# A change to a kernel

A Trainium2 kernel in raw Bass. Each change is traced through the code before it is run; then its result is given, and at the end why.

## The inputs

From the reference program:

~~~python
kernel_name = 'mk_cond_resid_d4_seqx_r4_804f51'
~~~

The reference program's inputs, by name, type and shape:

~~~text
x: float32 [128, 64, 1024]
itok_B_0_15: int32 [128]
itok_B_78_3631: int32 [128]
itok_B_1_7: int32 [128]
itok_B_8_3872: int32 [128]
L0_cond_weights: float32 [16, 64, 64]
L1_cond_log_dt: float32 [64]
L1_cond_C: float32 [64, 64, 2]
L1_cond_log_A_real: float32 [64, 64]
L1_cond_A_imag: float32 [64, 64]
L1_cond_D: float32 [64]
L2_cond_weight: float32 [1024, 1024]
L2_cond_bias: float32 [1024]
L2_cond_lora_a_weights: float32 [8, 16, 1024]
L2_cond_lora_b_weights: float32 [8, 1024, 16]
L2_cond_scaling_factors: float32 [8]
L3_cond_log_dt: float32 [64]
L3_cond_C: float32 [64, 64, 2]
L3_cond_log_A_real: float32 [64, 64]
L3_cond_A_imag: float32 [64, 64]
L3_cond_D: float32 [64]
~~~

## The kernel

This version passes the check below. Parts that the changes do not touch are left out, as marked.

~~~python
import math
from contextlib import ExitStack
import concourse.bass as bass
from concourse import mybir
ALU = mybir.AluOpType
ACT = mybir.ActivationFunctionType
F32 = mybir.dt.float32
F16 = mybir.dt.float16
I32 = mybir.dt.int32
U8 = mybir.dt.uint8
P = 128
B, C, T = 128, 64, 1024
NBLK = T // P
NID, NADAPT, RANK = 16, 8, 16
XS, WS = 32.0, 64.0
FS = XS * WS
PAIRS = B // 2
NXIN = 4
GPAIRS = 2
NF = 4
BF = B // NF
HALF = T // 2
STEPS = 16
# ... lines 24 to 27 left out
HW = 2 * B
NG = C // HG
TB = 16
CHUNK = TB * TB
NCH = T // CHUNK
TL = TB + 1
CH = 2 * C // NBLK
NLEFT, NRIGHT = 2, 2
LEFT = HG * TL
TAB = NLEFT * LEFT + NRIGHT * HG * TB + 2 * HG
# ... lines 38 to 45 left out
def at_least(engine, semaphore, value):
    if not (isinstance(value, int) and value <= 0):
        engine.wait_ge(semaphore, value)
def build(nc, x, ids0, len1, ids2, len3, w0, ssm1, ssm3, w2, bias2, lora_a, lora_b, lora_s, out):
    with ExitStack() as ctx:
        def sem(name):
            return ctx.enter_context(nc.semaphore(name))
        def sb(name, shape, dt):
            return ctx.enter_context(nc.sbuf_tensor(name, shape, dt))
        x1_dram = nc.dram_tensor("x1_scratch", [NBLK, NF, P, C, BF], F32).ap()
        krow_t = nc.dram_tensor("krow_scratch", [2, C, 2, KROW], F16)
# ... lines 57 to 59 left out
        ps = ctx.enter_context(nc.psum_tensor("ps", [P, 8, 512], F32))
        ident = sb("ident", [P, P], F32)
        w2t = sb("w2t", [P, NQ, 4, 2, NQ, P], F16)
        at = sb("at", [P, 2, NBLK, P], F16)
        bt = sb("bt", [P, 2, T], F16)
        adapter_scale = sb("adapter_scale", [P, B], F32)
        biasx = sb("biasx", [P, NBLK], F32)
        mask1 = sb("mask1", [P, NBLK, B], U8)
# ... lines 68 to 92 left out
        lowl = part_of(gbuf, 35, 1, F16)
        slot_c = part_of(gbuf, 36, 4, F16).rearrange("p (n s k o) -> p n s k o", n=2, s=2, k=NQ)
        w_slot = [w2t[:, 0:2, 3], w2t[:, 2:4, 3], slot_c]
        lowd = sb("lowd", [P, 2 * HW], F16)
        lowdh, lowdl = lowd[:, 0:HW], lowd[:, HW:2 * HW]
        khl = sb("khl", [P, 2 * CHUNK], F16)
        kh, kl = khl[:, 0:CHUNK], khl[:, CHUNK:2 * CHUNK]
        small = sb("small", [P, 64], F32)
        steps = sb("steps", [P, TB + TL], F32)
        d_row = sb("d_row", [TB, 2 * C], F32)
        arena = sb("arena", [P, 120 * 256], F32)
        def area(at_kb, kb, dt=F32):
            return part_of(arena, at_kb, kb, dt)
# ... lines 106 to 111 stand in the diff
        trowi = area(92, 4, I32)
        ids = area(96, 1.5, I32).rearrange("p (n b) -> p n b", n=3)
        idf = area(97.5, 1.5).rearrange("p (n b) -> p n b", n=3)
        biasn = area(99, 0.5)
        g3 = area(0, 4, F16).rearrange("p (h s t) -> p h s t", h=HG, s=2)
        g1 = area(4, 4, F16).rearrange("p (h s t) -> p h s t", h=HG, s=2)
        g1n = area(8, 4, F16).rearrange("p (h s t) -> p h s t", h=HG, s=2)
        s3l = area(8, 3, F16).rearrange("p (h k b) -> p h k b", h=HG, k=NCH - 1)
        x1_first = [area(at_kb, 8, F16).rearrange("p (h k b) -> p h k b", h=HG, k=NBLK) for at_kb in (16, 24)]
        x1_later = [area(at_kb, 8, F16).rearrange("p (h k b) -> p h k b", h=HG, k=NBLK) for at_kb in (96, 104)]
        x2h = area(32, 8, F16).rearrange("p (h k b) -> p h k b", h=HG, k=NBLK)
        x2l = area(40, 8, F16).rearrange("p (h k b) -> p h k b", h=HG, k=NBLK)
        x3h = area(48, 8, F16).rearrange("p (h k b) -> p h k b", h=HG, k=NBLK)
        v32_later = area(56, 6).rearrange("p (h n t) -> p h n t", h=HG, n=3)
        past = area(62, 8).rearrange("p (s t) -> p s t", s=2)
        m32_late = area(62, 4).rearrange("p (h t) -> p h t", h=HG)
        u32_late = area(66, 4).rearrange("p (h t) -> p h t", h=HG)
        m32_ahead = area(16, 4).rearrange("p (h t) -> p h t", h=HG)
        u32_ahead = area(12, 4).rearrange("p (h t) -> p h t", h=HG)
# ... lines 131 to 135 left out
        uh = area(70, 2, F16)
        ul = area(72, 2, F16)
        s3h = area(70, 3, F16).rearrange("p (h k b) -> p h k b", h=HG, k=NCH - 1)
        vd1 = area(74, 6, F16).rearrange("p (s h n t) -> p s h n t", s=2, h=HG, n=3)
        ut1 = area(80, 4, F16).rearrange("p (s m n) -> p s m n", s=2, m=2 * HG)
        tabs = [area(84 + 2 * v, 2) for v in range(2)]
        x3l = area(88, 8, F16).rearrange("p (h k b) -> p h k b", h=HG, k=NBLK)
        outt = area(96, 16).rearrange("p (h t) -> p h t", h=HG)
        x3part = [area(12 + 2 * n, 2) if n < 2 else area(112 + 2 * (n - 2), 2) for n in range(6)]
        tt_of = [area(16 + 4 * n, 4, F16).rearrange("p (s k f h b) -> p s k f h b", s=2, k=NQ, f=NF, h=2) for n in range(4)]
        x3t = area(112, 8, F16).rearrange("p (q s k t) -> p q s k t", q=2, s=2, k=NBLK)
# ... lines 147 to 166 left out
        onehot = sb("onehot", [NID, B], F32)
        zrow = sb("zrow", [P, P], F32)
        twin = sb("twin", [P, C], F32)
        consts_loaded = sem("consts_loaded")
        bias_loaded = sem("bias_loaded")
        iota_done = sem("iota_done")
        ids_loaded = sem("ids_loaded")
        w0_loaded = sem("w0_loaded")
        ssm_loaded = sem("ssm_loaded")
# ... lines 176 to 179 left out
        params_turned = sem("params_turned")
        turned_copied = sem("turned_copied")
        angles_ready = sem("angles_ready")
        sines_ready = sem("sines_ready")
        table_angles = sem("table_angles")
        table_sines = sem("table_sines")
        tables_ready = sem("tables_ready")
        k_summed = sem("k_summed")
        k_scaled = sem("k_scaled")
        d_added = sem("d_added")
        k_hi = sem("k_hi")
        k_split = sem("k_split")
        krow_stored = sem("krow_stored")
# ... lines 193 to 201 stand in the diff
        x1_kept = sem("x1_kept")
        x1_kept_last = sem("x1_kept_last")
        ids0_loaded = sem("ids0_loaded")
        x1_stored = [[sem(f"x1_stored{k}{part}") for part in range(NPART)] for k in range(2)]
        lrow_loaded = [sem(f"lrow_loaded{r}") for r in range(2)]
        wrow_loaded = sem("wrow_loaded")
        lora_ready = sem("lora_ready")
        w_rows = sem("w_rows")
        w_stored = sem("w_stored")
        w_loaded = [sem(f"w_loaded{n}") for n in range(3)]
        t_made = sem("t_made")
        t_hi = sem("t_hi")
        t_lo = sem("t_lo")
# ... lines 215 to 268 left out
        x_pairs = x.rearrange("(n q) c t -> (q c) n t", q=2)
# ... lines 270 to 279 left out
        def turned_tiles(n):
            tiles = ps[:, 6:8, :].rearrange("p q (m o) -> p (q m) o", m=4)
            return tiles.rearrange("p m o -> p o m") if n == LOT_B else tiles
        def lot_pieces(n, part):
            if n == LOT_B:
                return [(bt[:, part, :].rearrange("p (o j) -> p o j", j=NBLK), turned_tiles(n), WS)]
            if n == LOT_A:
                return [(at[:, part, :, :], turned_tiles(n), WS)]
            q, kind = lot_kind(n)
            if kind < 2:
                return [(stage[:, :, part, :], ps[:, 6:8, :], WS)]
            return [(w2t[:, q, 0:2, part], ps[:, 6:8, :].rearrange("p a (k o) -> p a k o", k=NQ), WS),
                    (w2t[:, q, 2, part], ps[:, 5, :].rearrange("p (k o) -> p k o", k=NQ), -WS)]
        def t_region(n):
            h0, k0 = T_AT[n]
            return x1_flat[:, k0 * NF:(k0 + NQ) * NF, h0:h0 + 2, :].rearrange("p m h b -> p m (h b)")
        def t_part(n, part):
# ... lines 297 to 302 stand in the diff
        def is_first(v, g):
            return v == 0 and isinstance(g, int) and g == 0
        def table_home(v, g):
            return v32_first if is_first(v, g) else v32_later
        def base_home(v, g):
            return u32_first if is_first(v, g) else u32_ahead if made_ahead(v, g) else u32_late
        def tab_home(v, g):
            return tab_first if is_first(v, g) else tabs[v]
        def made_ahead(v, g):
            return v == 0 and not (isinstance(g, int) and g < 2)
        LAST_ORDER = (2, 3, 0, 1)
        eye = zrow[:, 0:P // 2].bitcast(F16)
        def out_row(g, n):
# ... lines 316 to 327 left out
            return tab[r][:, :, n * LEFT:(n + 1) * LEFT].rearrange("p q (r a) -> p q r a", a=TL)
        def right_slot(r, n):
            at0 = NLEFT * LEFT + n * HG * TB
            return tab[r][:, :, at0:at0 + HG * TB].rearrange("p q (r j) -> p q r j", j=TB)
        def four(tile):
            return tile.rearrange("p (q r a) -> p q r a", q=HG, r=HG)
        def made(v, g):
            if v == 0:
                return 2 * g - 1 if isinstance(g, int) and g else (0 if isinstance(g, int) else 2 * g - 1)
            return 2 * NG - 1 if isinstance(g, int) and g == NG - 1 else 2 * g + 2
        def param_block(n):
            at0 = 1024 + n * P if n < 5 else 768
            return prm[:, at0:at0 + P]
# ... lines 341 to 356 stand in the diff
                th, f = unit_of(i, half)
                sp.dma_start(x1_dram[NPART * th + part, f, :, HG:C, :].rearrange("p d b -> p (d b)"),
                             xq[:, half, part, HG:C].rearrange("p d b -> p (d b)")).then_inc(x1_stored[half][part], 16)
            def stage0(i, first):
                for m in range(2 * STEPS):
                    if m % 2 == 0:
                        load_x(i, m // 2)
            def load_g(v, g):
                src = bass.AP(krow_t, (HG * g) * (2 * KROW) + v * (C * 2 * KROW), [[1, P], [2 * KROW, HG], [KROW, 2], [1, CHUNK]])
                to = g1n_first if is_first(v, g) else (g1n, g3)[v].rearrange("p h s t -> p (h s) t")
                if is_first(v, g):
                    src = bass.AP(krow_t, 0, [[1, P], [4 * KROW, 2], [KROW, 4], [1, CHUNK]])
                    for q in range(2):
                        sp.dma_start(to[:, q], src[:, q]).then_inc(g1_loaded, 8 * 2)
                else:
                    sp.dma_start((g1n, g3)[v], src).then_inc((g1_loaded, g3_loaded)[v], 16)
            def load_tab(v, g, n):
                cols = (slice(0, NLEFT * LEFT), slice(NLEFT * LEFT, TAB))[n]
                sp.dma_start(tab_home(v, g)[:, cols], tab_dram[bass.ds(NG * v + g, 1)].rearrange("o p n -> (o p) n")[:, cols]).then_inc(
                    tab_loaded[v], 16)
            def load_x1(g, h, k0):
                rows = slice(k0 * NF, (k0 + NQ) * NF)
                src = x1_dram.rearrange("k f p d b -> p (k f) d b")[:, rows, bass.ds(HG * g + h, 2)]
                sp.dma_start(x1_flat[:, rows, h:h + 2].rearrange("p m h b -> p m (h b)"),
                             src.rearrange("p m d b -> p m (d b)")).then_inc(x1_loaded[h // 2], 16)
            def wait_u(v, g):
                sp.wait_ge(u_lo, made(v, g) + 1)
            def turn_u(v, g):
                for part, uu in enumerate((uh, ul)):
                    sp.dma_start_transpose(ut[v][:, part], uu).then_inc(u_turned[v], 16)
# ... lines 387 to 389 left out
            sp.wait_ge(tab_stored[0], 16)
            sp.wait_ge(w2_turned, LOT_W + 3 * 3)
            for n in range(2):
                load_tab(0, 0, n)
            sp.wait_ge(krow_stored, 16 + 32)
            load_g(0, 0)
            stage0(NBLK // 2 - 1, False)
            sp.wait_ge(x1_stored[0][NPART - 1], 16 * NBLK // 2)
# ... lines 398 to 401 left out
            sp.wait_ge(krow_stored, 16 + 32 * (NBLK // 2 + 1))
            sp.wait_ge(tab_stored[0], 16 * (NBLK // 4 + 1))
# ... lines 404 to 406 left out
            sp.wait_ge(v_lo, 1)
            for n in range(2):
                load_tab(0, 1, n)
            for part in range(NPART):
                sp.wait_ge(x1_stored[1][part], 16 * NBLK // 2)
            def turn_x3(g, h):
                for part, xx in enumerate((x3h, x3l)):
                    sp.dma_start_transpose(x3t[:, h % 2, part], xx[:, h].rearrange("p k b -> p (k b)")).then_inc(x3_turned[h], 16)
            def load_part(g, n):
                h0, k0 = T_AT[n]
                sp.wait_ge(t_lo, 4 * (g - 1) + n + 1)
# ... lines 418 to 420 left out
            def body(g, more1, more2):
# ... lines 422 to 429 left out
                sp.wait_ge(x3_lo, NBLK * (g + 1))
# ... lines 431 to 434 left out
                for h in range(2, HG if more1 else 2):
                    sp.wait_ge(past_ready, HG * g + h - 1)
# ... lines 437 to 439 left out
                for n in range(HG):
                    h = out_row(g, n)
                    sp.wait_ge(c3_past, HG * g + n + 1)
                    sp.dma_start(out[:, bass.ds(HG * g + h, 1), :].rearrange("b o t -> b (o t)"), outt[:, h]).then_inc(out_stored[h], 16)
# ... lines 444 to 448 left out
                if isinstance(g, int) and g == 0:
                    sp.wait_ge(krow_stored, 16 + 32 * NBLK)
                    for r in range(2):
                        sp.wait_ge(tab_stored[r], 16 * NBLK // 2)
                if more1:
                    sp.wait_ge(c3_summed, HG * (g + 1))
                    load_g(1, g + 1)
            body(0, True, True)
            with sp.Fori(1, NG - 2) as g:
                body(g, True, True)
            body(NG - 2, True, False)
            body(NG - 1, False, False)
            for h in range(HG):
                sp.wait_ge(out_stored[h], 16 * NG)
# ... lines 463 to 468 stand in the diff
            pool.wait_ge(iota_done, 4)
            nc.gpsimd.affine_select(out=ident[:, :], in_=ident[:, :], compare_op=ALU.not_equal, fill=1.0, base=0,
                                    pattern=[[-1, P]], channel_multiplier=1).then_inc(iota_done, 1)
# ... lines 472 to 478 stand in the diff
                return tab[:, at0:at0 + LEFT].rearrange("p (h a) -> p h a", a=TL)
            def left_of(tab, n):
                t = left_row(tab, n)
                return t[:, :, 0:TB].rearrange("p h (a o) -> p h a o", o=1).to_broadcast([P, HG, TB, TB])
            def right_of(tab, n):
                at0 = NLEFT * LEFT + n * HG * TB
                t = tab[:, at0:at0 + HG * TB]
                return t.rearrange("p (h o j) -> p h o j", h=HG, o=1).to_broadcast([P, HG, TB, TB])
            def make_tables(v, g):
                n = made(v, g)
                pool.wait_ge(tab_loaded[v], 32 * (g + 1))
                if v == 1:
                    at_least(pool, c3_past, HG * g)
# ... lines 492 to 499 left out
                at_least(pool, v_made, 2 * n)
                re, im = [tab_now[:, TAB - (2 - k) * HG:TAB - (1 - k) * HG].rearrange("p (h o) -> p h o", o=1).to_broadcast([P, HG, TL])
# ... lines 502 to 514 left out
                at_least(pool, u_lo, n)
# ... lines 516 to 520 left out
                at_least(pool, v_lo, n)
# ... lines 522 to 524 left out
                decay = tab_now[:, 0:2 * LEFT].rearrange("p (s h a) -> p h s a", s=2, a=TL)[:, :, :, TB:TL].to_broadcast([P, HG, 2, C])
                eye = twin[:, :].rearrange("p (o s n) -> p o s n", o=1, s=1).to_broadcast([P, HG, 2, C])
                d4 = (v32[:, :, 2, :] if v == 0 else v32[:, :, 2, ::-1]).rearrange("p h (s n) -> p h s n", s=2)
                ptt(d4, eye, decay, ALU.mult).then_inc(v_made, 1)
            def mix_rows(q):
                if q == 0:
                    pool.wait_ge(wrow_loaded, 16 * NBLK)
                rows, low = raw[:, q], slice(0, NQ * P)
                high = slice(NQ * P, T)
# ... lines 534 to 561 left out
            body(0, True)
            with pool.Fori(1, NG - 2) as g:
                body(g, True)
            body(NG - 2, False)
            body(NG - 1, False)
        @block.tensor
        def _(pe):
            pe.wait_ge(w0_ready, 1)
            src = w0n[0:NID, :].rearrange("i (c d) -> i d c", d=C)
            for dgroup in range(8):
                for e in range(8):
                    for q in range(2):
                        mm = nc.tensor.matmul(ps[q * C:(q + 1) * C, dgroup, e * PAIRS:(e + 1) * PAIRS], src[:, 8 * dgroup + e, :],
                                              onehot[:, :].rearrange("i (n q) -> i q n", q=2)[:, q, :], start=True, stop=True)
                mm.then_inc(pick_summed, 1)
            pe.wait_ge(pick_copied, 8)
            def turn_params():
                pe.wait_ge(params_ready, 1)
                nc.tensor.transpose(ps[:, 5, 0:NBLK], biasn[0:NBLK, :], ident[0:NBLK, 0:NBLK])
                for n in range(6):
                    o = ps[:, 4, n * P:(n + 1) * P] if n < 4 else ps[:, 5, (n - 3) * P:(n - 2) * P]
                    mm = nc.tensor.transpose(o, param_block(n), ident[:, :])
                mm.then_inc(params_turned, 1)
            def sum_k(c, bank=4):
                pe.wait_ge(tables_ready, c + 1)
                if isinstance(c, int) and c == 0:
                    pe.wait_ge(turned_copied, 1)
                at_least(pe, k_scaled, c)
                for h in range(CH):
                    mm = nc.tensor.matmul(ps[0:TB, bank, h * TB:(h + 1) * TB], left_k[:, h * TL + 1:h * TL + TL],
                                          turn_r[:, h * TB:(h + 1) * TB], start=True, stop=True)
                mm.then_inc(k_summed, 1)
            def turn_lot(n):
# ... lines 595 to 602 left out
                at_least(pe, w2_hi, n)
                at_least(pe, w2_lo, n)
# ... lines 605 to 609 left out
                    rows = raw[:, q, 0].rearrange("p (m i) -> p m i", m=NBLK)
                for m in range(NBLK):
                    mm = nc.tensor.transpose(ps[:, 6 + m // 4, (m % 4) * P:(m % 4 + 1) * P], rows[:, m], ident[:, :])
                if n >= LOT_W and kind == 2:
                    for m in range(NQ):
                        mm = nc.tensor.transpose(ps[:, 5, m * P:(m + 1) * P],
                                                 raw[:, q, 1].rearrange("p (m i) -> p m i", m=NBLK)[:, NQ + m], ident[:, :])
                mm.then_inc(w2_turned, 1)
            def stage0(i, first):
                for m in range(2 * STEPS):
                    n = 2 * STEPS * i + m
                    s = m % NXH
                    k, step, odd = m // STEPS, m % STEPS // 2, m % 2
# ... lines 623 to 634 stand in the diff
                        continue
                    if first and k == 0:
                        if step == 1:
                            turn_params()
                        if step == 3:
                            turn_lot(LOT_A)
                        if step == 5:
                            turn_lot(LOT_B)
                    else:
                        if step == 2:
                            sum_k(blk - 1)
                        first_lot, second_lot = lots_of(blk)
                        if first_lot is not None and step == 3:
# ... lines 648 to 650 left out
            pe.wait_ge(iota_done, 5)
# ... lines 652 to 654 left out
            pe.wait_ge(s0_even_out, NBLK * STEPS // 2)
            pe.wait_ge(s0_odd_out, NBLK * STEPS // 2)
            g_of = (g1, g3)
            def states(v, g, k):
# ... lines 659 to 669 left out
                if v == 0 and k == 1:
                    at_least(pe, s2_read, NREAD * g)
                hi, lo = x1_parts(g) if v == 0 else (x3h, x3l)
                for h in range(HG):
                    o = ps[:, bank, h * B:(h + 1) * B]
                    for q, (part, xx) in enumerate([(0, hi), (0, lo), (1, hi)]):
                        for blk in range(2):
                            mm = nc.tensor.matmul(o, ut[v][:, part, 2 * h + blk, :], xx[:, h, 2 * k + blk, :],
                                                  start=(h == 0 and q == 0 and blk == 0), stop=(k == 0 and q == 2 and blk == 1),
                                                  skip_group_check=True)
                if k:
# ... lines 681 to 683 left out
                    for h in range(HG):
                        o = ps[:, bank, h * B:(h + 1) * B]
                        for q, (part, ss) in enumerate([(0, 0), (0, 1), (1, 0)]):
                            mm = nc.tensor.matmul(o, vd[v][:, part, h, (2, 0)[v], :], st[v][ss][:, h, k - 1, :], start=False,
                                                  stop=(q == 2), skip_group_check=True)
                mm.then_inc(st_summed[v], 1)
            def near1(g, h):
# ... lines 691 to 703 left out
                elif h < 2:
                    pe.wait_ge(s2_out, NOUT * g if h else NOUT * g - 4)
                    at_least(pe, c3_out, HG * (g - 1))
                else:
                    pe.wait_ge(c1_out, HG * g + h - 1)
                for bank in range(2):
                    for d in range(2):
                        for q, (part, xx) in enumerate([(0, x1h), (0, x1l), (1, x1h)]):
                            o = ps[:, b0 + bank, :].rearrange("p (k b) -> p k b", k=4)
# ... lines 713 to 717 left out
            def far1(g, h):
# ... lines 719 to 721 left out
                for bank in range(2):
                    for d in range(2):
                        for q, (part, ss) in enumerate([(0, 0), (0, 1), (1, 0)]):
                            w = vd[0][:, part, h, d, :]
                            last = d == 1 and q == 2
                            if bank == 0:
                                mm = nc.tensor.matmul(ps[:, b0, (2 + d) * B:(3 + d) * B], w, st[0][ss][:, h, 0, :],
                                                      start=False, stop=last)
                            else:
                                o = ps[:, b0 + 1, :].rearrange("p (k two b) -> p k two b", k=2, two=2)[:, :, d, :]
                                mm = nc.tensor.matmul(o, w, st[0][ss][:, h, 1:3, :], start=False, stop=last)
                mm.then_inc(c1_summed, 1)
            def stage2(g):
# ... lines 735 to 738 left out
                def low_products():
                    for k in range(NBLK):
                        for q, (part, xx) in enumerate(products):
                            mm = nc.tensor.matmul(ps[:, 7, :], at[:, part, k, :], xx[:, :, k, :],
                                                  start=(k == 0 and q == 0), stop=(k == NBLK - 1 and q == 2))
                    mm.then_inc(low_summed, 1)
# ... lines 745 to 754 left out
                def block(bank, p, weight, parts, fresh, done):
                    for n in range(2):
                        for k in range(NQ):
                            for q, (part, xx) in enumerate(parts):
                                last = k == NQ - 1 and q == 2
                                mm = nc.tensor.matmul(ps[:, bank, n * HW:(n + 1) * HW], weight(p, n, part, k), xx[:, :, k],
                                                      start=(fresh and n == 0 and k == 0 and q == 0), stop=(last and done),
                                                      skip_group_check=True)
                    return mm
                def delta(bank, p, row, parts, done):
                    for n in range(2):
                        o = row + 2 * p + n
                        for q, (part, xx) in enumerate(parts):
                            mm = nc.tensor.matmul(ps[:, bank, n * HW:(n + 1) * HW], bt[:, part, o * P:(o + 1) * P], xx,
                                                  start=False, stop=(done and q == 2), skip_group_check=True)
                    return mm
# ... lines 771 to 785 left out
                at_least(pe, c3_out, HG * g)
# ... lines 787 to 824 left out
            def near3(g, n):
# ... lines 826 to 835 left out
                for j in range(NBLK):
                    bank, c0 = b0 + j // 4, j % 4 // 2 * CHUNK
                    w, g0 = (CHUNK, 0) if j % 2 == 0 else (P, P)
                    for xx, parts in ((x3h, (0, 1)), (x3l, (0,))):
                        for part in parts:
                            nc.tensor.matmul(ps[:, bank, c0:c0 + w], xx[:, h, j, :], g3[:, h, part, g0:g0 + w],
                                             start=(j % 4 == 0 and xx is x3h and part == 0), stop=False,
                                             skip_group_check=True)
            def far3(g, n):
# ... lines 845 to 847 left out
                for k in range(NCH - 1):
                    bank, c0 = b0 + (k + 1) // 2, (k + 1) % 2 * CHUNK
                    for ss, parts in ((0, (0, 1)), (1, (0,))):
                        for part in parts:
                            mm = nc.tensor.matmul(ps[:, bank, c0:c0 + CHUNK], st[1][ss][:, h, k, :],
                                                  vd[1][:, part, h, 1:3, :].rearrange("p n t -> p (n t)"), start=False, stop=(ss == 1),
                                                  skip_group_check=True)
                mm.then_inc(c3_summed, 1)
            def turn_past(g, n):
# ... lines 857 to 865 left out
                for j in range(NBLK):
                    for xx in (x3h, x3l):
                        mm = nc.tensor.matmul(ps[:, b0 + j // 4, j % 4 * P:(j % 4 + 1) * P], xx[:, h, j, :], eye,
                                              start=(xx is x3h), stop=(xx is x3l))
                mm.then_inc(past_turned, 1)
# ... lines 871 to 922 left out
        def _(act):
            def load_weights(n):
                act.dma_start(raw[:, n % NQ, n // NQ], w2[n * P:(n + 1) * P, :]).then_inc(wrow_loaded, 16)
            def load_adapters():
                act.dma_start(lrow[LOT_A], lora_a.rearrange("a r i -> (a r) i")).then_inc(lrow_loaded[LOT_A], 16)
                act.dma_start(lora_raw.rearrange("p (a n) -> p a n", a=NADAPT),
                              lora_b.rearrange("a (p m) r -> p a (m r)", m=NBLK)).then_inc(lrow_loaded[LOT_B], 16)
            def store_k(c):
                act.wait_ge(k_split, c + 1)
                rows = krow.rearrange("v h s n -> (v h) s n")[bass.ds(c * CH, CH)]
                for part, half in enumerate((kh, kl)):
                    act.dma_start(rows[:, part, 0:CHUNK].rearrange("h (a b) -> a h b", a=TB),
                                  half[0:TB, :].rearrange("a (h b) -> a h b", h=CH)).then_inc(krow_stored, 16)
# ... lines 936 to 941 stand in the diff
                act.dma_start(prm[rows, 63:64], log_dt.rearrange("(h o) -> h o", o=1)).then_inc(ssm_loaded, 16)
                act.dma_start(prm[rows, 64:128], log_ar).then_inc(ssm_loaded, 16)
                act.dma_start(prm[rows, 128:192], a_imag).then_inc(ssm_loaded, 16)
                act.dma_start(prm[rows, 192:320], cc.rearrange("h n r -> h (n r)")).then_inc(ssm_loaded, 16)
                act.dma_start(prm[0:TB, 320 + v * C:320 + (v + 1) * C], dd.rearrange("(o h) -> o h", o=1).to_broadcast([TB, C])).then_inc(ssm_loaded, 16)
            def load_scale(a):
                act.dma_start(rank_scale[a * RANK:(a + 1) * RANK, :],
                              lora_s[a:a + 1].rearrange("(o a) -> o a", o=1).to_broadcast([RANK, 1])).then_inc(consts_loaded, 16)
            act.dma_start(biasn[0:NBLK, :], bias2.rearrange("(k o) -> k o", k=NBLK)).then_inc(bias_loaded, 16)
# ... lines 951 to 957 stand in the diff
                    nc.scalar.activation(prm[:, 704:832], prm[:, 704:832], ACT.Sin).then_inc(sines_ready, 1)
                    nc.scalar.activation(prm[:, 832:896], prm[:, 512:576], ACT.Tanh, scale=0.5).then_inc(sines_ready, 1)
                act.wait_ge(pick_summed, dgroup + 1)
                for q in range(2):
                    rows = slice(q * C, (q + 1) * C)
                    e = nc.scalar.activation(pick[rows, :, q * C + 8 * dgroup:q * C + 8 * dgroup + 8],
                                             ps[rows, dgroup, :].rearrange("p (e n) -> p n e", e=8), ACT.Copy, scale=FS)
                e.then_inc(pick_copied, 1)
                load_weights(dgroup)
            load_adapters()
            def copy_turned():
                act.wait_ge(params_turned, 1)
                nc.scalar.activation(turned[:, 0:4, :].rearrange("p n r -> p (n r)"), ps[:, 4, :], ACT.Copy).then_inc(turned_copied, 1)
# ... lines 971 to 982 left out
            def scale_k(c, bank=4):
                act.wait_ge(k_summed, c + 1)
                nc.scalar.activation(kf[0:TB, :], ps[0:TB, bank, 0:CH * TB], ACT.Copy, scale=WS).then_inc(k_scaled, 1)
            def lot_hi(n):
                act.wait_ge(w2_turned, n + 1)
                nc.scalar.activation(act_gate, pcol, ACT.Copy)
                if n >= LOT_W and lot_kind(n)[1] < 2:
                    at_least(act, w_stored, 32 * (2 * lot_kind(n)[0] + lot_kind(n)[1]))
# ... lines 991 to 1001 left out
            def copy_even(i, m):
                half, g = m // STEPS, m % STEPS // 2
                if g == 0:
                    for part in range(NPART):
                        at_least(act, x1_stored[half][part], 16 * i)
                    at_least(act, x1_kept, 2 * i + half - 1)
                act.wait_ge(s0_summed, 2 * STEPS * i + m + 1)
                nc.scalar.activation(xq[:, half, 0:2, :, 2 * GPAIRS * g:2 * GPAIRS * (g + 1)],
                                     ps[:, m % NXH, :].rearrange("p (k b d) -> p k d b", k=2, d=C), ACT.Copy).then_inc(s0_even_out, 1)
            def store_x1(i, half, part):
                act.wait_ge(s0_even_out, (2 * i + half + 1) * (STEPS // 2))
                act.wait_ge(s0_odd_out, (2 * i + half + 1) * (STEPS // 2))
                th, f = unit_of(i, half)
                act.dma_start(x1_dram[NPART * th + part, f, :, HG:C, :].rearrange("p d b -> p (d b)"),
                              xq[:, half, part, HG:C].rearrange("p d b -> p (d b)")).then_inc(x1_stored[half][part], 16)
            def stage0(i, first):
                for m in range(2 * STEPS):
                    k, step = m // STEPS, m % STEPS // 2
# ... lines 1020 to 1024 left out
                    elif not first:
                        copy_even(i - 1, 2 * STEPS - 2)
# ... lines 1027 to 1055 left out
            def x1_split_hi(g, h):
# ... lines 1057 to 1059 left out
                else:
                    act.wait_ge(x1_loaded[h // 2], 32 * g)
                    at_least(act, out_stored[h // 2], 16 * (g - 1))
# ... lines 1063 to 1066 left out
            def table_hi(v, g):
                n = made(v, g)
                act.wait_ge(v_made, 2 * n + 2)
                if v == 0:
                    at_least(act, c1_summed, HG * g)
                else:
                    at_least(act, c3_summed, HG * g)
# ... lines 1074 to 1078 left out
            def bases_hi(v, g):
                n = made(v, g)
                act.wait_ge(u_made, n + 1)
                if v == 0:
                    if isinstance(g, int) and g == 1:
                        act.wait_ge(u_turned[0], 32)
                    at_least(act, u_turned[1], 32 * (g - 1))
                    at_least(act, c3_summed, HG * (g - 1))
# ... lines 1087 to 1093 left out
            def state_hi(v, g, k):
# ... lines 1095 to 1097 left out
                nc.scalar.activation(st[v][0][:, :, k, :], ps[:, bank, :].rearrange("p (h b) -> p h b", h=HG), ACT.Copy,
# ... lines 1099 to 1102 left out
            copy_even(NBLK // 2 - 1, 2 * STEPS - 2)
            act.wait_ge(s0_even_out, NBLK * STEPS // 2)
# ... lines 1105 to 1118 left out
            def read_part(g, p, bank, n_sum, row, slot, load=None):
# ... lines 1120 to 1122 left out
                for n in range(2):
                    o = row + 2 * p + n
                    e = nc.scalar.activation(x3part[slot + p][:, n * HW:(n + 1) * HW], ps[:, bank, n * HW:(n + 1) * HW], ACT.Identity,
                                             bias=biasx[:, o:o + 1], scale=XS / FS)
                e.then_inc(s2_read, 1)
            def x3_quarter(xx, h0, row):
                return xx[:, h0:h0 + 2, row:row + 2, :].rearrange("p h k b -> p k h b")
            def split_hi3(g, n, h0, row, slot):
# ... lines 1131 to 1134 left out
                nc.scalar.activation(x3_quarter(x3h, h0, row), x3part[slot].rearrange("p (k h b) -> p k h b", k=2, h=2),
                                     ACT.Copy).then_inc(x3_hi, 1)
            def past_half(g, h):
# ... lines 1138 to 1142 left out
                at_least(act, c3_past, n - 1)
# ... lines 1144 to 1160 left out
            def body(g, more1, more2):
# ... lines 1162 to 1167 left out
                for h in range(HG):
                    at_least(act, x3_turned[h], 32 * g)
                at_least(act, x3_lo, NBLK * g)
# ... lines 1171 to 1174 left out
                at_least(act, past_ready, HG * g)
# ... lines 1176 to 1240 left out
                for n in range(HG):
                    h = out_row(g, n)
                    act.wait_ge(c3_summed, HG * g + n + 1)
                    at_least(act, out_stored[h], 16 * g)
                    nc.scalar.activation(outt[:, h].rearrange("p (m c) -> p m c", m=NCH),
                                         ps[:, 2 * (n % 2):2 * (n % 2) + 2, :].rearrange("p n (q c) -> p (n q) c", q=2)[:, :, ::-1],
# ... lines 1247 to 1254 left out
                        t_split_hi(g + 1, n)
            body(0, True, True)
            with act.Fori(1, NG - 2) as g:
                body(g, True, True)
            body(NG - 2, True, False)
            act.wait_ge(krow_stored, 16 + 32 * NBLK)
            nc.scalar.activation(eye, ident[:, :], ACT.Copy, scale=1.0 / XS).then_inc(eye_ready, 1)
            body(NG - 1, False, False)
        @block.vector
        def _(dve):
            step = [0]
            def link(ins):
                step[0] += 1
# ... lines 1268 to 1283 stand in the diff
            link(nc.vector.tensor_copy(len3f, len3i))
            nc.vector.tensor_copy(steps[:, 0:TB], trow[:, 0:TB])
            nc.vector.tensor_copy(steps[:, TB:TB + TL], trow[:, 0:TL * TB].rearrange("p (l s) -> p l s", s=TB)[:, :, 0])
            for k in range(NBLK):
                ts(mask1[:, k, :], idf[:, 1, :], tcol[:, k:k + 1], None, ALU.is_gt).then_inc(masks_ready, 1)
            ts(past3[:, :], trow[:, :], len3f, None, ALU.is_ge).then_inc(masks_ready, 1)
            def col(n, w=64):
                return prm[:, 64 * n:64 * n + w]
            def exp_exact(dst, src, t1, t2, t3):
                link(ts(t1, src, 1.0 / math.log(2.0), ROUND, ALU.mult, ALU.add))
                link(ts(t1, t1, ROUND, -126.0, ALU.subtract, ALU.max))
                link(stt(t2, t1, -LN2_HI, src, ALU.mult, ALU.add))
                link(stt(t2, t1, -LN2_LO, t2, ALU.mult, ALU.add))
# ... lines 1297 to 1312 left out
            dve.wait_ge(ssm_loaded, 160)
# ... lines 1314 to 1328 left out
            link(ts(quarter_own, pcol, float(C), 0.25, ALU.is_lt, ALU.mult))
            link(ts(quarter_adv, quarter_own, 0.25, None, ALU.add))
            for n, (half, quarter) in enumerate(((half_own, quarter_own), (half_adv, quarter_adv))):
                ts(half[:, 0:1], quarter, 0.5, None, ALU.subtract)
                ts(half[:, 1:2], quarter, 0.5, None, ALU.add)
# ... lines 1334 to 1361 left out
            nc.vector.tensor_copy(param_block(0)[:, 0:C], re)
            nc.vector.tensor_copy(param_block(0)[:, C:2 * C], re)
            nc.vector.tensor_copy(param_block(1)[:, 0:C], col(14))
            nc.vector.tensor_copy(param_block(1)[:, C:2 * C], col(14))
            for n, source in ((2, t[13]), (3, t[14]), (4, t[11]), (5, t[12])):
                ts(param_block(n)[:, 0:C], source, 2.0, None, ALU.mult)
                ts(param_block(n)[:, C:2 * C], source, -2.0, None, ALU.mult)
# ... lines 1369 to 1371 left out
            right_steps = steps[:, 0:TB].rearrange("p (q r a) -> p q r a", q=1, r=1).to_broadcast([P, HG, HG, TB])
            left_steps = steps[:, TB:TB + TL].rearrange("p (q r a) -> p q r a", q=1, r=1).to_broadcast([P, HG, HG, TL])
# ... lines 1374 to 1376 left out
            def param(c, n, w):
                return turned[:, n, bass.ds(c * CH, CH)].rearrange("p (q r o) -> p q r o", q=HG, o=1).to_broadcast([P, HG, HG, w])
            def round_off(tile, angle, quarter, low, high, c, n):
                table_link(ts(tile, angle, quarter, ROUND, ALU.add, ALU.add), c, n)
# ... lines 1381 to 1385 left out
            def right_angles(c, r, i):
                at_least(dve, tab_stored[r], 16 * i)
# ... lines 1388 to 1397 left out
            def combine_a(c, r):
                dve.wait_ge(table_sines, c + 1)
                at_least(dve, k_summed, c)
# ... lines 1401 to 1404 left out
                nc.vector.tensor_copy(four(turn_r)[0:C, :, :, ::-1], right_slot(r, 0)[0:C])
                nc.vector.tensor_copy(four(turn_r)[C:2 * C, :, :, ::-1], right_slot(r, 1)[C:2 * C])
# ... lines 1407 to 1431 left out
            def copy_odd(i, m):
                half, g = m // STEPS, m % STEPS // 2
                if g == 0:
                    for part in range(NPART):
                        at_least(dve, x1_stored[half][part], 16 * i)
                dve.wait_ge(s0_summed, 2 * STEPS * i + m + 1)
                nc.vector.tensor_copy(xq[:, half, 2:4, :, 2 * GPAIRS * g:2 * GPAIRS * (g + 1)],
                                      ps[:, m % NXH, :].rearrange("p (k b d) -> p k d b", k=2, d=C)).then_inc(s0_odd_out, 1)
            def keep_x1(i, half):
                unit = 2 * i + half
                dve.wait_ge(s0_even_out, (unit + 1) * (STEPS // 2))
                dve.wait_ge(s0_odd_out, (unit + 1) * (STEPS // 2))
                th, f = unit_of(i, half)
                k0 = 2 if unit == NBLK - 1 else 0
                kept = ts(x1f[:, NPART * th + k0:NPART * (th + 1), f], xq[:, half, k0:NPART, 0:HG, :], 1.0, None, ALU.mult)
                kept.then_inc(x1_kept, 1)
            def turned_bias():
                dve.wait_ge(params_turned, 1)
                ts(biasx[:, :], ps[:, 5, 0:NBLK], XS, None, ALU.mult)
                ts(turned[:, 4:6, :].rearrange("p n r -> p (n r)"), ps[:, 5, P:3 * P], 1.0, None, ALU.mult)
                dve.wait_ge(turned_copied, 1)
            def stage0(i, first, last=False):
                for m in range(1, 2 * STEPS, 2):
                    k, step = m // STEPS, m % STEPS // 2
# ... lines 1456 to 1458 left out
                    elif not first:
                        copy_odd(i - 1, 2 * STEPS - 1)
# ... lines 1461 to 1493 left out
            def turn_g1(g):
                dve.wait_ge(g1_loaded, 16 * (g + 2))
                at_least(dve, c1_summed, HG * g)
                if isinstance(g, int) and g == 0:
                    dve.wait_ge(g1_loaded, 32)
                    dve.wait_ge(s0_summed, NBLK * STEPS)
# ... lines 1500 to 1514 left out
            def state_lo(v, g, k):
# ... lines 1516 to 1518 left out
                stt(st[v][1][:, :, k, :], ps[:, bank, :].rearrange("p (h b) -> p h b", h=HG), XS / FS, st[v][0][:, :, k, :],
# ... lines 1520 to 1528 left out
            def take_conv1(g, h):
# ... lines 1530 to 1532 left out
                nc.vector.copy_predicated(x1_flat[:, :, h], batch_parts(mask1[:, :, :]),
                                          ps[:, b0:b0 + 2, :].rearrange("p n (m b) -> p (n m) b", b=BF)).then_inc(c1_out, 1)
# ... lines 1535 to 1538 left out
            copy_odd(NBLK // 2 - 1, 2 * STEPS - 1)
# ... lines 1540 to 1580 left out
            def take_turned(g, n):
                b0 = 4 + 2 * (n % 2)
                take_past(g, n, ps[:, b0:b0 + 2, :].rearrange("p n c -> p (n c)"), past_turned, n + 1)
            def body(g, more1, more2):
# ... lines 1585 to 1588 left out
                tt(lowf, ps[:, 7, :].rearrange("p (h b) -> p h b", h=HG),
                   adapter_scale[:, :].rearrange("p (o b) -> p o b", o=1).to_broadcast([P, HG, B]), ALU.mult).then_inc(low_scaled, 1)
# ... lines 1591 to 1598 left out
                for h in range(HG):
                    at_least(dve, x3_turned[h], 32 * g)
# ... lines 1601 to 1604 left out
                def x3_quarter(xx, h0, row):
                    return xx[:, h0:h0 + 2, row:row + 2, :].rearrange("p h k b -> p k h b")
                def add_part(n, bank, slot):
                    dve.wait_ge(s2_summed, NSUM * g + OUT_SUMS[n])
                    dve.wait_ge(s2_read, NREAD * g + 1 + n)
                    stt(x3part[slot], ps[:, bank, :], XS / FS, x3part[slot], ALU.mult, ALU.add).then_inc(s2_out, 1)
                def lo3(n, h0, row, slot):
                    dve.wait_ge(x3_hi, NBLK * g + n + 1)
                    tt(x3_quarter(x3l, h0, row), x3part[slot].rearrange("p (k h b) -> p k h b", k=2, h=2),
                       x3_quarter(x3h, h0, row), ALU.subtract).then_inc(x3_lo, 1)
# ... lines 1615 to 1690 left out
def kernel(**inputs):
# ... lines 1692 to 1701 left out
    out = nc.dram_tensor("out_0_dram", (B, C, T), _mybir.dt.float32, kind="ExternalOutput").ap()
    def ssm(p):
        return tuple(ap[f"{p}_cond_{n}"] for n in ("log_dt", "C", "log_A_real", "A_imag", "D"))
# ... lines 1705 to 1709 left out
~~~

## The check

Each version is built for the chip and then run in the instruction-level simulator with its race detector on. The run must end, and the outputs must be finite and agree with the reference within bounds. A version can fail by a data race, a semaphore race, a deadlock, NaN or inf, wrong values, a read of memory that it has not written, or a refusal by the build. The simulator fills memory that was never written with NaN and refuses most reads of bytes that still belong to an earlier tile.

## Change 1, to the kernel above

~~~diff
--- before.py
+++ after.py
@@ -106,6 +106,7 @@
         pick = area(0, 32).rearrange("p (n d) -> p n d", n=PAIRS)
         xin = area(32, 16).rearrange("p (s n t) -> p s n t", s=NXIN, n=GPAIRS)
         tab = [t.rearrange("p (q n) -> p q n", q=HG) for t in (part_of(gbuf, 16, HG * TAB / 256), area(48, HG * TAB / 256))]
+        x_ahead = area(104, 16).rearrange("p (s n t) -> p s n t", s=NXIN, n=GPAIRS)
         xq = area(56, 64).rearrange("p (f k d b) -> p f k d b", f=2, k=NPART, d=C)
         w0n = area(56, 16)
         trow = area(88, 4)
@@ -193,9 +194,11 @@
         zeros_ready = sem("zeros_ready")
         w0_ready = sem("w0_ready")
         pick_cleared = sem("pick_cleared")
+        pick_half_cleared = sem("pick_half_cleared")
         pick_summed = sem("pick_summed")
         pick_copied = sem("pick_copied")
         x_loaded = [sem(f"x_loaded{s}") for s in range(NXIN)]
+        x_ahead_loaded = [sem(f"x_ahead_loaded{s}") for s in range(NXIN)]
         s0_summed = sem("s0_summed")
         s0_even_out = sem("s0_even_out")
         s0_odd_out = sem("s0_odd_out")
@@ -297,6 +300,19 @@
             return tt_of[n][:, part].rearrange("p k f h b -> p (k f) (h b)")
         def batch_parts(tile):
             return tile.rearrange("p k (f b) -> p (k f) b", f=NF)
+        def is_ahead(i, l):
+            return i == 0 and NXIN <= l < 2 * NXIN
+        def x_slot(i, l):
+            return (x_ahead if is_ahead(i, l) else xin)[:, l % NXIN]
+        def x_slot_free(i, l):
+            if i == 0 and l < 2 * NXIN:
+                return 0
+            back = 2 * NXIN if i == 0 and l < 3 * NXIN else NXIN
+            return 2 * STEPS * i + 2 * (l - back + 1)
+        def x_arrived(i, l):
+            if is_ahead(i, l):
+                return x_ahead_loaded[l % NXIN], 16
+            return x_loaded[l % NXIN], 16 * (STEPS // NXIN * i + l // NXIN + (1 if i == 0 and l < NXIN else 0))
         def unit_of(i, half):
             return i // 2, i % 2 * 2 + half
         X1_ORDER = (2, 3, 0, 1)
@@ -341,16 +357,17 @@
         block = ctx.enter_context(nc.Block())
         @block.sync
         def _(sp):
-            for n, row in enumerate((ids0, len1, ids2)):
-                sp.dma_start(ids[:, n, :], row.rearrange("(o b) -> o b", o=1).to_broadcast([P, B])).then_inc(ids_loaded if n else ids0_loaded, 16)
+            for half in range(2):
+                cols = slice(half * (C * C // 2), (half + 1) * (C * C // 2))
+                sp.dma_start(w0n[0:NID, cols], w0.rearrange("i c d -> i (c d)")[:, cols]).then_inc(w0_loaded, 16)
+            for n, row in ((1, len1), (2, ids2)):
+                sp.dma_start(ids[:, n, :], row.rearrange("(o b) -> o b", o=1).to_broadcast([P, B])).then_inc(ids_loaded, 16)
             sp.dma_start(len3i, len3.rearrange("(b o) -> b o", o=1)).then_inc(ids_loaded, 16)
-            for quarter in range(4):
-                cols = slice(quarter * (C * C // 4), (quarter + 1) * (C * C // 4))
-                sp.dma_start(w0n[0:NID, cols], w0.rearrange("i c d -> i (c d)")[:, cols]).then_inc(w0_loaded, 16)
+            sp.wait_ge(ssm_loaded, 160)
             def load_x(i, l):
-                at_least(sp, s0_summed, 2 * STEPS * i + 2 * (l - NXIN + 1))
+                at_least(sp, s0_summed, x_slot_free(i, l))
                 at0, t0 = i % 2 * 2 * STEPS + l * GPAIRS, i // 2 * HALF
-                sp.dma_start(xin[:, l % NXIN], x_pairs[:, at0:at0 + GPAIRS, t0:t0 + HALF]).then_inc(x_loaded[l % NXIN], 16)
+                sp.dma_start(x_slot(i, l), x_pairs[:, at0:at0 + GPAIRS, t0:t0 + HALF]).then_inc(x_arrived(i, l)[0], 16)
             def store_x1(i, half, part):
                 sp.wait_ge(s0_even_out, (2 * i + half + 1) * (STEPS // 2))
                 sp.wait_ge(s0_odd_out, (2 * i + half + 1) * (STEPS // 2))
@@ -463,6 +480,8 @@
         @block.gpsimd
         def _(pool):
             nc.gpsimd.iota(pcoli, [[0, 1]], base=0, channel_multiplier=1).then_inc(iota_done, 1)
+            for n in range(4):
+                nc.gpsimd.memset(pick[:, PAIRS // 2 + 8 * n:PAIRS // 2 + 8 * (n + 1), :], 0.0).then_inc(pick_cleared, 1)
             nc.gpsimd.iota(tcoli, [[P, NBLK]], base=0, channel_multiplier=1).then_inc(iota_done, 1)
             nc.gpsimd.iota(trowi[:, 0:T], [[1, T]], base=0, channel_multiplier=0).then_inc(iota_done, 1)
             nc.gpsimd.memset(ident[:, :], 0.0).then_inc(iota_done, 1)
@@ -472,7 +491,6 @@
             pool.wait_ge(iota_done, 5)
             nc.gpsimd.tensor_tensor(twin[:, :], ident[:, 0:C], ident[:, C:2 * C], ALU.add).then_inc(twin_ready, 1)
             nc.gpsimd.memset(zrow[:, :], 0.0).then_inc(zeros_ready, 1)
-            nc.gpsimd.memset(area(0, 32), 0.0).then_inc(pick_cleared, 1)
             ptt = nc.gpsimd.tensor_tensor
             def left_row(tab, n):
                 at0 = n * LEFT if n < NLEFT else TAB + (n - NLEFT) * LEFT
@@ -623,12 +641,12 @@
                     blk = 2 * i + k
                     l = m // 2
                     if not odd:
-                        pe.wait_ge(x_loaded[l % NXIN], 16 * (STEPS // NXIN * i + l // NXIN + 1))
+                        pe.wait_ge(*x_arrived(i, l))
                     at_least(pe, (s0_even_out, s0_odd_out)[odd], STEPS * i + m // 2 - 1)
                     for j in range(GPAIRS):
                         for kk in range(2):
                             at0, t0 = (kk * GPAIRS + j) * P, (2 * odd + kk) * P
-                            mm = nc.tensor.matmul(ps[:, s, at0:at0 + P], xin[:, l % NXIN, j, t0:t0 + P],
+                            mm = nc.tensor.matmul(ps[:, s, at0:at0 + P], x_slot(i, l)[:, j, t0:t0 + P],
                                                   pick[:, i % 2 * 2 * STEPS + l * GPAIRS + j, :], start=True, stop=True)
                     mm.then_inc(s0_summed, 1)
                     if not odd:
@@ -936,6 +954,7 @@
             def store_tab(c, r):
                 act.wait_ge(tables_ready, c + 1)
                 act.dma_start(tab_dram[bass.ds(c * HG, HG)].rearrange("q p n -> p q n"), tab[r]).then_inc(tab_stored[r], 16)
+            act.dma_start(ids[:, 0, :], ids0.rearrange("(o b) -> o b", o=1).to_broadcast([P, B])).then_inc(ids0_loaded, 16)
             for v in range(2):
                 rows = slice(v * C, (v + 1) * C)
                 log_dt, cc, log_ar, a_imag, dd = ssm[v]
@@ -951,7 +970,6 @@
             act.wait_ge(zeros_ready, 1)
             act.dma_start(krow.rearrange("v h s n -> (v h) s n")[:, :, CHUNK:],
                           zrow[:, :].bitcast(F16).rearrange("p (s n) -> p s n", s=2)).then_inc(krow_stored, 16)
-            act.wait_ge(pick_cleared, 1)
             for dgroup in range(8):
                 if dgroup == 5:
                     act.wait_ge(angles_ready, 1)
@@ -1268,16 +1286,19 @@
                 ins.then_inc(dve_step, 1)
                 dve.wait_ge(dve_step, step[0])
             ts, tt, stt = nc.vector.tensor_scalar, nc.vector.tensor_tensor, nc.vector.scalar_tensor_tensor
-            dve.wait_ge(iota_done, 3)
+            for n in range(4):
+                nc.vector.memset(pick[:, 8 * n:8 * (n + 1), :], 0.0).then_inc(pick_half_cleared, 1)
+            dve.wait_ge(iota_done, 1)
             nc.vector.tensor_copy(pcol, pcoli)
             dve.wait_ge(ids0_loaded, 16)
             link(nc.vector.tensor_copy(idf[:, 0, :], ids[:, 0, :]))
             ts(onehot[:, :], idf[0:NID, 0, :], pcol[0:NID, :], None, ALU.is_equal)
-            dve.wait_ge(w0_loaded, 64)
+            dve.wait_ge(w0_loaded, 32)
             diag = w0n[0:NID, 0:C * C]
             diag = bass.AP(diag.tensor, diag.offset, [diag.ap[0], [C + 1, C]])
             ts(diag, diag, 1.0, None, ALU.add).then_inc(w0_ready, 1)
             dve.wait_ge(ids_loaded, 48)
+            dve.wait_ge(iota_done, 3)
             nc.vector.tensor_copy(idf[:, 1:3, :], ids[:, 1:3, :])
             nc.vector.tensor_copy(tcol, tcoli)
             nc.vector.tensor_copy(trow[:, :], trowi[:, :])
~~~

### Trace

1. The diff, hunk by hunk.
 - `x_ahead = area(104, 16)`: a second four-slot x buffer at arena KB 104 to 120.
 - New semaphores `pick_half_cleared` and `x_ahead_loaded[0..3]`.
 - Helpers `is_ahead`, `x_slot`, `x_slot_free`, `x_arrived`.
 - SP: w0 goes first in two DMAs, the ids0 load goes away, a wait on `ssm_loaded` 160 is added, and `load_x` uses the helpers.
 - Pool: four memsets of pick pairs 32..63 after the first iota; the `area(0, 32)` memset is removed.
 - PE: wait and operand come from the helpers.
 - ACT: the ids0 load is added; `act.wait_ge(pick_cleared, 1)` is removed.
 - DVE: four memsets of pick pairs 0..31; waits `iota_done` 1, then 3 later; `w0_loaded` 32.

2. Coverage of the clear. `pick` is 64 pairs x 128 fp32 = 32 KB. DVE writes pairs 0-7, 8-15, 16-23, 24-31. Pool writes 32-39, 40-47, 48-55, 56-63. That is the whole of KB 0 to 32, with no overlap between the two engines. These are SBUF fp32 writes, which both engines can make.

3. Is the Pool half ordered before ACT's writes to pick? Nothing printed now waits on `pick_cleared`. ACT still executes `act.wait_ge(zeros_ready, 1)` ahead of the dgroup loop. That increment comes from the `zrow` memset, issued on Pool after all four pick memsets. The Trainium skill (GPSIMD Engine Reference) says consecutive Pool instructions are no barrier between cores, so this needs care. Each core starts N+1 only after its own share of N, and an instruction completes only when all eight cores are done, writes drained. Completion of the zrow memset therefore implies that every core finished the pick memsets. Its semaphore is a real wait, which is what that warning asks for.

4. Is the DVE half ordered? Nothing waits on `pick_half_cleared`. ACT's first pick write waits for `pick_summed` >= 1. PE reaches it after `pe.wait_ge(w0_ready, 1)`, and `w0_ready` is incremented by the diag `ts`, behind the memsets on DVE. Between them `link(...)` waits for `dve_step`. The PSUM page of the Trainium skill gives VectorE a strict FIFO. The `onehot` write, with no increment of its own, reaches PE through the same `w0_ready`. The chain is memset, `w0_ready`, `pick_summed`, ACT copy.

5. PE reads pick in stage 0 after `pe.wait_ge(pick_copied, 8)`. ACT made those increments after both chains above, so the off-diagonal zeros are visible too.

6. Does the earlier clear hit another tenant of KB 0 to 32? The old Pool memset there was ordered only after Pool's iota work. Printed views in that range (`g3`, `g1`, `g1n`, `s3l`, `x1_first`, `m32_ahead`, `u32_ahead`, `x3part`, `tt_of`) belong to later phases. The left-out views cannot be checked.

7. Iota waits. Pool increments `iota_done` in order: pcoli 1, tcoli 2, trowi 3, ident 4, select 5. DVE waits 1 before reading `pcoli` and 3 before `tcoli` and `trowi`. The pick memsets increment another semaphore, so these counts stand. ids[:,1:3] is read after `ids_loaded` 48, fed by len1, ids2, len3: 3 x 16 = 48.

8. ids0 is loaded on ACT with `ids0_loaded` +16, and DVE waits 16 before `ids[:, 0, :]`. w0: two DMAs of 2048 columns cover 4096, giving 32, and DVE waits 32.

9. Could SP's new wait hang? `ssm_loaded` gets five DMAs for each of two v, 10 x 16 = 160, the number DVE also waits for. In the printed lines ACT issues them before its first wait. w0 and the ids loads that DVE needs precede the wait on SP. No cycle appears.

10. x counts, i = 0.
 - l = 0..3: `x_slot_free` 0, slot xin[l], arrival 16*(0+0+1) = 16.
 - l = 4..7: no wait, x_ahead[l-4], its own semaphore at 16.
 - l = 8: back 8, wait 2*(8-8+1) = 2. xin[0] was last read by m = 0 and 1, so 2 is exact. Arrival 16*2 = 32, the second increment.
 - l = 11: wait 8, last reader l = 3 at m = 7.
 - l = 12: back 4, wait 2*9 = 18, last reader l = 8 at m = 17. Arrival 48.
 - l = 15: wait 24, last reader l = 11.

11. Later trips. i = 1, l = 0: wait 32 + 2*(-3) = 26; last reader was l = 12 of i = 0, m = 24 and 25. Arrival 16*(4+0) = 64, the fourth DMA on that slot. i = 3, l = 15: wait 96 + 24 = 120, last reader l = 11 at global m 119. Arrival 16*(12+3) = 240; DMAs on x_loaded[3] number 3 + 4*3 = 15, and 15 x 16 = 240. Each DMA on a slot is issued after PE consumed the previous one, so two never share a semaphore in flight.

12. Does `i == 0` misbehave with a loop register? The printed stage 0 slices in Python with i (`at0:at0 + GPAIRS`), and `keep_x1` tests `unit == NBLK - 1` to choose a slice. That matches integer unrolling; the calls for i below 3 are partly left out.

13. Does x_ahead collide with xq? `xq = area(56, 64)` has half 0 at 56 to 88 and half 1 at 88 to 120, so x_ahead lies on half 1, parts 2 and 3. Its readers are PE m = 8..15. The first half-1 writes are `copy_even` at m = 16, waiting for `s0_summed` 17, and `copy_odd` at m = 17, waiting for 18. The count reaches 17 only after m = 15 completed. PE had also waited for all four x_ahead DMAs, so the load-to-copy order holds as well.

14. Early tenants of 104 to 120: w0n 56-72, trow 88-92, trowi 92-96, ids and idf to 99, biasn to 99.5. None touches 104. `x1_later`, `outt`, `x3t` and `x3part` come later than xq. `prm`, `lrow` and the *_first views other than `x1_first` have left-out homes, so an overlap there cannot be excluded or shown.

15. Operand shapes. `x_slot(i, l)[:, j, t0:t0+P]` has the same [P, 128] fp32 form as before, and x_ahead has xin's layout. Five more semaphores are added to a set whose total is not fully printed.

16. Weighing. Every printed suspicion closes. The riskiest new access is the x_ahead load over xq half 1, closed by the `s0_summed` wait of 2*STEPS*i + m + 1 in the copies. Next is the lost `pick_cleared` wait, closed by `zeros_ready`. What remains is an unseen early tenant of KB 104 to 120. The forecast is that the version passes.

Verdict before the run: it passes the check (chance of passing: 84 in 100).

### Result

The version passed the check. It also gave the right result on a Trainium2 chip.

## Why change 1 passed

A near version failed with a data race:

~~~text
RaceCondition: Serialization hazard (Pool instruction with Q7 core 4 writing SBUF partitions 64-79 then Pool instruction with Q7 core 0 writing SBUF partitions 64-79): the earlier instruction is Pool instruction #6 and engine Pool is only synchronized with Pool instructions through #4 when the current instruction issues; two Q7 cores both reading, or both writing, the same 16 SBUF partitions at the same time can corrupt data and hang the Pool engine (seen on trn2 hardware). Make the Pool engine wait for the earlier instruction's completion before it issues the current one.
Earlier instruction:
[cut]
~~~

From that version to this one:

~~~diff
--- before.py
+++ after.py
@@ -482,5 +482,5 @@
             nc.gpsimd.iota(pcoli, [[0, 1]], base=0, channel_multiplier=1).then_inc(iota_done, 1)
             for n in range(4):
-                nc.gpsimd.memset(pick[C:P, 16 * n:16 * (n + 1), 0:C], 0.0).then_inc(pick_cleared, 1)
+                nc.gpsimd.memset(pick[:, PAIRS // 2 + 8 * n:PAIRS // 2 + 8 * (n + 1), :], 0.0).then_inc(pick_cleared, 1)
             nc.gpsimd.iota(tcoli, [[P, NBLK]], base=0, channel_multiplier=1).then_inc(iota_done, 1)
             nc.gpsimd.iota(trowi[:, 0:T], [[1, T]], base=0, channel_multiplier=0).then_inc(iota_done, 1)
@@ -594,6 +594,4 @@
                 mm.then_inc(pick_summed, 1)
             pe.wait_ge(pick_copied, 8)
-            pe.wait_ge(pick_cleared, 4)
-            pe.wait_ge(pick_half_cleared, 4)
             def turn_params():
                 pe.wait_ge(params_ready, 1)
@@ -1290,5 +1288,5 @@
             ts, tt, stt = nc.vector.tensor_scalar, nc.vector.tensor_tensor, nc.vector.scalar_tensor_tensor
             for n in range(4):
-                nc.vector.memset(pick[0:C, 16 * n:16 * (n + 1), C:P], 0.0).then_inc(pick_half_cleared, 1)
+                nc.vector.memset(pick[:, 8 * n:8 * (n + 1), :], 0.0).then_inc(pick_half_cleared, 1)
             dve.wait_ge(iota_done, 1)
             nc.vector.tensor_copy(pcol, pcoli)
~~~

The easiest place to break was the group of Pool memsets slipped in right after `nc.gpsimd.iota(pcoli, ...)` with no wait between them. What keeps them safe is the operand `pick[:, PAIRS // 2 + 8 * n:PAIRS // 2 + 8 * (n + 1), :]`. It starts at partition 0 and spans all 128, so each Q7 core serves the same 16 partitions as in the full-height Pool instructions around it.

The near version wrote `pick[C:P, 16 * n:16 * (n + 1), 0:C]`, which starts at partition 64. Cores are counted from the operand's start, so core 0 then serves partitions 64-79, which core 4 serves in an instruction starting at 0. The message reports exactly this: core 4 writing 64-79, then core 0 writing 64-79, with Pool synchronized only through #4. The pair is likely the `pcoli` iota and the first such memset. The rule comes from the message and the settled core count. It concerns partitions, so different bytes do not help.

The clear reaches ACT's pick writes through later work. On Pool, the `zrow` memset increments `zeros_ready`, which ACT awaits. On DVE, `w0_ready` leads to PE and then `pick_summed`.

The trace in hindsight. The forecast was right. Step 3 decided the lost `pick_cleared` wait: same-engine Pool work, closed by `zeros_ready`. Its argument that each core finishes "its own share of N" before N+1 holds whichever partitions a core serves. The step did not check the start partitions, which decide whether two cores can write the same 16 partitions at once. They are 0 in the pick and `zrow` memsets; the core-map hazard of the near version was never raised.

Recounted: 10 x 16 = 160, slot 3 takes 3 + 4*3 = 15 DMAs and 240, waits 26 and 120, xq half 1 at 88 to 120.

Steps 6, 12 and 14 rested on left-out views or calls. The passing check settles their overlap doubts for the simulator, and the chip run gave the right result.

To carry over. When Pool instructions are added or reshaped with no wait between neighbours, compare the start partitions of their operands: a different start hands the same 16 partitions to another Q7 core, even when the bytes differ.
